# A change to a kernel

A Trainium2 kernel in raw Bass. Each change is traced through the code before it is run; then its result is given, and at the end why.

## The inputs

The reference program's inputs, by name, type and shape:

~~~text
L0_attn_x: float32 [4, 512, 128]
L0_attn_emb_weight: float32 [32, 16]
L0_attn_qkv_w: float32 [3072, 128]
L0_attn_o_w: float32 [128, 1024]
L0_ffn_router_w: float32 [160, 128]
L0_ffn_expert_bias: float32 [160]
L0_ffn_w_gate: float32 [160, 64, 128]
L0_ffn_w_down: float32 [160, 128, 64]
L0_ffn_w_gate_shared: float32 [64, 128]
L0_ffn_w_down_shared: float32 [128, 64]
L0_c: float32 [4, 128]
L0_wmod: float32 [128, 768]
~~~

## The kernel

This version passes the check below. Parts that the changes do not touch are left out, as marked.

~~~python
import math
from contextlib import ExitStack
import numpy as np
import concourse.bass as bass
from concourse import mybir
from concourse.alu_op_type import AluOpType as ALU
F32 = mybir.dt.float32
F32R = mybir.dt.float32r
ACT = mybir.ActivationFunctionType
AX = mybir.AxisListType
P = 128
B, S, D = 4, 512, 128
H, HD = 16, 64
NBUCKET, MAXDIST = 32, 128
E, I, TOPK = 160, 64, 8
ROUTED = 2.5
LN_EPS, SUM_EPS = 1e-5, 1e-9
T = B * S
QT = S // P
NT = T // P
HPAIRS = H // 2
UNITS = 2 * QT
EPAIRS = E // 2
STRIP = 2 * S - P
QKV = 3 * H * HD
HIGH, LOW = 0, 1
PASSES = ((HIGH, HIGH), (HIGH, LOW), (LOW, HIGH))
BANK_PROJ, BANK_S, BANK_T, BANK_O, BANK_Y = 0, 2, 4, 6, 7
BANK_ACC, BANK_G = 0, 4
ACT_COPIES = (0, 2, 4, 6)
SUMS_AFTER = 3
DEPTH = 4
HALF = T // 2
ROUND = 2 * DEPTH
LAG = 3
# ... lines 36 to 50 left out
def adaln_block(nc, x, emb, qkv_t, o_t, router_t, expert_bias, gate_t_in, down_t, gate_shared_t,
                down_shared_t, c_t, wmod, bucket_onehot, identity, out):
    tables = {False: transpose_users(HPAIRS + 2), True: transpose_users(HPAIRS)}
    NU = HPAIRS * (UNITS + 1)
    NA = HPAIRS * (len(ACT_COPIES) + 1)
    NV = NU - NA
    G = HPAIRS * UNITS
    PAIR_STACKED = 4 * 16
    STACKED = PAIR_STACKED * HPAIRS // 2
    bias_rows = nc.dram_tensor("bias_rows", [H, 2 * S], F32, kind="Internal").ap()
    comb_rows = nc.dram_tensor("comb_rows", [EPAIRS, 2, T], F32, kind="Internal").ap()
    ctx = ExitStack()
    with ctx:
        def sb(name, shape, dt=F32):
            return ctx.enter_context(nc.sbuf_tensor(name, shape, dt))
        def sem(name):
            return ctx.enter_context(nc.semaphore(name))
        ps = ctx.enter_context(nc.psum_tensor("ps", [P, 8, 512], F32))
        ident = sb("ident", [P, P])
        x_all = sb("x_all", [P, B, QT * D])
        wT = sb("wT", [P, 2, QKV], F32R)
        woT = sb("woT", [P, HPAIRS, D])
        hT = sb("hT", [P, B, 2, S], F32R)
        hcur = sb("hcur", [P, 2, S], F32R)
        strips = sb("strips", [P, H * STRIP])
        PT = sb("PT", [P, 2, 2 * QT * S])
        work = PT[:, :, :].rearrange("p a n -> p (a n)")
# ... lines 78 to 82 left out
        s_sb = sb("s_sb", [P, 2, S])
        prob = sb("prob", [P, 4, S])
# ... lines 85 to 91 left out
        modT = sb("modT", [P, 6, B])
        gate_t = sb("gate_t", [P, 2, B])
        cT = sb("cT", [P, B])
        cS = sb("cS", [P, B])
        stats = sb("stats", [P, NT, 6])
        mv = sb("mv", [P, NT, 2])
        std = sb("std", [P, NT])
        rstd = sb("rstd", [P, NT])
        routerT = sb("routerT", [P, E])
        wgsT = sb("wgsT", [P, I])
        wdsT = sb("wdsT", [I, D])
        ebias = sb("ebias", [1, E])
        ones = sb("ones", [1, P])
# ... lines 105 to 112 left out
        h2 = work[:, 0:2048].rearrange("p (c s) -> p c s", c=B)
        xn2 = work[:, 2048:4096].rearrange("p (n d) -> p n d", d=D)
        probs = work[:, 4096:4096 + NT * E].rearrange("p (n e) -> p n e", e=E)
        top8 = work[:, 6656:6784].rearrange("p (n k) -> p n k", k=TOPK)
        rest = work[:, 6784:6784 + QT * E].rearrange("p (n e) -> p n e", e=E)
        comb = work[:, 7424:7424 + QT * E].rearrange("p (n e) -> p n e", e=E)
        tsum = sb("tsum", [P, 2, NT])
        cb = strips[:, 0:DEPTH * T].rearrange("p (r t) -> p r t", r=DEPTH)
        combT = strips[:, 8192:8192 + T]
        combT2 = strips[0:E - P, 10240:10240 + T]
        w_in = strips[:, 12288:12288 + DEPTH * 2 * P].rearrange("p (r n) -> p r n", r=DEPTH)
# ... lines 124 to 126 left out
        weighted = work[:, 0:4 * HALF].rearrange("p (a n) -> p a n", n=HALF)
        h_high = stack[:, :, :, :, :].rearrange("p a b c s -> p (a b c s)").rearrange("p (a n) -> p a n", n=HALF)
        h_low = wT_flat[:, 2 * HALF:6 * HALF].rearrange("p (a n) -> p a n", n=HALF)
        hw = prob
        ld = {n: sem("ld_" + n) for n in ("ident", "c", "wmod", "emb", "onehot", "x", "qkv", "ow", "small",
                                          "row", "strips", "hcur")}
        sil_done, mod_mm, mod_done = sem("sil_done"), sem("mod_mm"), sem("mod_done")
        row_mm, row_out = sem("row_mm"), sem("row_out")
        grp_mm, grp_high, grp_used = sem("grp_mm"), sem("grp_high"), sem("grp_used")
        var_done, std_done, xn_done, full_done = sem("var_done"), sem("std_done"), sem("xn_done"), sem("full_done")
# ... lines 137 to 140 left out
        s_s, s_ttr, s_exp, s_t = sem("scores"), sem("biased"), sem("exped"), sem("transposed")
        s_ca, s_cd = sem("copied_by_act"), sem("copied_by_dve")
        s_v, s_vc, s_pv = sem("v_projected"), sem("v_copied"), sem("pv_done")
        s_rinv, s_wide, s_o = sem("rinv_done"), sem("rinv_widened"), sem("o_normed")
        s_ymm, s_yg, s_ytr, s_x2 = sem("y_added"), sem("y_gated"), sem("y_transposed"), sem("x_updated")
        s_lg, s_sig, s_comb, s_ctr, s_cev, s_cst = (sem("logits"), sem("sigmoid"), sem("combine"),
                                                    sem("comb_transposed"), sem("comb_copied"), sem("comb_stored"))
        s_sg, s_ss, s_sd = sem("shared_gate"), sem("shared_silu"), sem("shared_down")
        s_wi = [sem(f"weights_loaded{r}") for r in range(DEPTH)]
        s_cb = [sem(f"rows_loaded{r}") for r in range(DEPTH)]
        s_wh, s_w = sem("weights_high"), sem("weights_split")
        s_g, s_silu, s_mul, s_d = sem("gated"), sem("silu_done"), sem("weighted"), sem("down_done")
        s_hh, s_hl = sem("weighted_high"), sem("weighted_low")
        s_z, s_ztr, s_fin, s_out = sem("z_done"), sem("z_transposed"), sem("final"), sem("stored")
        X2_AHEAD = 1
        W_AHEAD, MUL_AHEAD = DEPTH, ROUND
        def copied(b, user, last):
            _, engine, count = tables[last][1][user]
            return (s_ca, b * NA + count) if engine == "act" else (s_cd, b * NV + count)
        def copy_unit(copy, n, u, number):
            head, qt = divmod(u, QT)
            dst = PT[:, n % 2, head * QT * S:(head + 1) * QT * S].rearrange("p (k s) -> p k s", s=S)
            return copy(dst[:, :, qt * P:(qt + 1) * P],
                        ps[:, BANK_T + number % 2, :].rearrange("p (k s) -> p k s", s=P))
        apart = sem("apart")
        block = ctx.enter_context(nc.Block())
        @block.sync
        def _(sp):
# ... lines 169 to 191 left out
            def stack_pair(b, n):
                par = n % 2
                if n >= 2:
                    sp.wait_ge(s_s, b * G + UNITS * (n - 1))
                    sp.sem_inc(apart, 1)
                projected = b * HPAIRS + (n + 1)
                halves = ((0, slice(0, HD), slice(HD, P)), (1, slice(HD, P), slice(0, HD)))
                sp.wait_ge(s_qkh, projected)
                sp.sem_inc(apart, 1)
                for head, own, _ in halves:
                    sp.dma_start(stack[own, par, head, :, :].bitcast(F32),
                                 qkH[own, :, :].bitcast(F32)).then_inc(s_stack[par], 16)
                sp.wait_ge(s_qkl, projected)
                sp.sem_inc(apart, 1)
                for head, own, other in halves:
                    sp.dma_start(stack[other, par, head, :, :].bitcast(F32),
                                 qk[own, 2 * par:6:5 - 2 * par, :].bitcast(F32)).then_inc(s_stack[par], 16)
            for n in range(3):
                stack_pair(0, n)
            with sp.Fori(0, B - 1) as b:
                for n in range(2, HPAIRS + 2):
                    if n == HPAIRS - 1:
                        sp.wait_ge(s_v, b * (HPAIRS // 2) + HPAIRS // 2)
                        sp.sem_inc(apart, 1)
                        sp.dma_start(hcur[:, :, :].bitcast(F32), hT[:, bass.ds(b + 1, 1), :, :].rearrange(
                            "p o l s -> p (o l) s").bitcast(F32)).then_inc(ld["hcur"], 16)
                    stack_pair(b, n + 1)
            for n in range(2, HPAIRS - 1):
                stack_pair(B - 1, n + 1)
            sp.wait_ge(s_cev, 2 * B)
            flat = comb_rows.rearrange("n two t -> (n two) t")
            sp.dma_start(flat[0:P, :], combT).then_inc(s_cst, 16)
            sp.dma_start(flat[P:E, :], combT2).then_inc(s_cst, 16)
            def load_pair(i, r):
                sp.wait_ge(s_w, i * DEPTH + (r + 1))
                sp.sem_inc(apart, 1)
                sp.dma_start(w_in[:, r, 0:P], gate_t_in[:, bass.ds(i * (DEPTH * P) + r * P, P)]).then_inc(s_wi[r], 16)
                sp.dma_start(w_in[:, r, P:2 * P], down_t[bass.ds(i * (DEPTH * P) + r * P, P), :]).then_inc(s_wi[r], 16)
                sp.wait_ge(s_mul, i * ROUND + 2 * (r + 1))
                sp.sem_inc(apart, 1)
                for half in range(2):
                    row = comb_rows[bass.ds(i * DEPTH + r, 1), half, :]
                    sp.dma_start(cb[half * I:(half + 1) * I, r, :], row.broadcast_to([I, T])).then_inc(s_cb[r], 16)
            sp.wait_ge(s_cst, 32)
            with sp.Fori(0, EPAIRS // DEPTH) as i:
                for r in range(DEPTH):
                    load_pair(i, r)
            for b in range(B):
                sp.wait_ge(s_fin, b + 1)
                sp.dma_start(out[b].rearrange("(t p) d -> p t d", p=P),
                             x_all[:, b, :].rearrange("p (t d) -> p t d", d=D)).then_inc(s_out, 16)
            sp.wait_ge(s_out, 16 * B)
        @block.tensor
        def _(pe):
# ... lines 246 to 298 left out
            def bank_for(b, user, final):
                users, table = tables[final]
                number = table[user][0]
                if number >= 2:
                    pe.wait_ge(*copied(b, users[number - 2], final))
                return BANK_T + number % 2
            def transpose_probs(b, n, u, final):
                pe.wait_ge(s_exp, b * G + (UNITS * n + u + 1))
                bank = bank_for(b, ("T", n, u), final)
                for kb in range(QT):
                    last = nc.tensor.transpose(ps[:, bank, kb * P:(kb + 1) * P],
                                               prob[:, u % 4, kb * P:(kb + 1) * P], ident[:, :])
                last.then_inc(s_t, 1)
# ... lines 312 to 327 left out
            def spread_sums(b, n, final):
                pe.wait_ge(s_wide, b * HPAIRS + (n + 1))
                bank = bank_for(b, ("R", n, 0), final)
                for qt in range(QT):
                    last = nc.tensor.transpose(ps[:, bank, qt * P:(qt + 1) * P], rinv_wide[:, qt, :], ident[:, :])
                last.then_inc(s_t, 1)
            def project_out(b, n):
                hp = n % HPAIRS
                pe.wait_ge(s_o, b * HPAIRS + (n + 1))
                if hp == 0:
                    pe.wait_ge(s_x2, b + (n // HPAIRS + X2_AHEAD))
                nc.tensor.matmul(ps[:, BANK_Y, :], woT[:, hp, :], oT[:, n % 2, :], start=hp == 0,
                                 stop=hp == HPAIRS - 1, skip_group_check=True).then_inc(s_ymm, 1)
            def transpose_y(b):
                pe.wait_ge(s_yg, b + 1)
                for t in range(QT):
                    last = nc.tensor.transpose(ps[:, BANK_Y, t * P:(t + 1) * P], yT[:, t * P:(t + 1) * P], ident[:, :])
                last.then_inc(s_ytr, 1)
            def pair(b, n, final=False):
                def ahead(u):
                    if not (final and n == HPAIRS - 1 and u >= UNITS):
                        scores(b, n + u // UNITS, u % UNITS)
                ahead(2)
                if n >= 2:
                    project_out(b, n - 2)
                transpose_probs(b, n, 0, final)
                ahead(3)
                if n >= 1:
                    attend(b, n - 1, 0, final)
                if not (final and n == HPAIRS - 1):
                    project_qk(b, n + 1)
                transpose_probs(b, n, 1, final)
                ahead(4)
                transpose_probs(b, n, 2, final)
                if n >= 1:
                    attend(b, n - 1, 1, final)
                ahead(5)
                if n >= 1:
                    attend(b, n - 1, 2, final)
                transpose_probs(b, n, 3, final)
                if n >= 1:
                    spread_sums(b, n - 1, final)
                ahead(6)
                transpose_probs(b, n, 4, final)
                if n % 2 == 0:
                    project_v(b, n)
                ahead(7)
                if n == HPAIRS + 1:
                    transpose_y(b)
                transpose_probs(b, n, 5, final)
                if n >= 1:
                    attend(b, n - 1, 3, final)
                ahead(8)
                transpose_probs(b, n, 6, final)
                ahead(9)
                transpose_probs(b, n, 7, final)
# ... lines 384 to 403 left out
            transpose_y(B - 1)
            pe.wait_ge(s_ttr, B * G)
            for b in range(B):
                pe.wait_ge(xn_done, B + b + 1)
                for t in range(QT):
                    last = nc.tensor.transpose(ps[:, BANK_S + b, t * P:(t + 1) * P], xn2[:, QT * b + t, :], ident[:, :])
                last.then_inc(grp_mm, 1)
            pe.wait_ge(ld["small"], 64)
            for n in range(NT):
                b = n // QT
                pe.wait_ge(full_done, B + b + 1)
                if n >= 2:
                    pe.wait_ge(s_sig, n - 1)
                nc.tensor.matmul(ps[:, BANK_O + n % 2, 0:E], h2[:, b, (n % QT) * P:(n % QT + 1) * P], routerT[:, :],
                                 start=True, stop=False)
                nc.tensor.matmul(ps[:, BANK_O + n % 2, 0:E], ones[0:1, :], ebias[0:1, :], start=False,
                                 stop=True).then_inc(s_lg, 1)
            for b in range(B):
                pe.wait_ge(s_comb, b + 1)
                pe.wait_ge(grp_used, 2 * B)
                if b >= 1:
                    pe.wait_ge(s_cev, 2 * b)
                for t in range(QT):
                    nc.tensor.transpose(ps[:, BANK_S, t * P:(t + 1) * P], comb[:, t, 0:P], ident[:, :])
                for t in range(QT):
                    last = nc.tensor.transpose(ps[0:E - P, BANK_S + 1, t * P:(t + 1) * P], comb[:, t, P:E], ident[:, :])
                last.then_inc(s_ctr, 1)
            for b in range(B):
                if b >= 2:
                    pe.wait_ge(s_ss, b - 1)
                nc.tensor.matmul(ps[0:I, BANK_G + b % 2, :], wgsT[:, :], h2[:, b, :], start=True,
                                 stop=True).then_inc(s_sg, 1)
            pe.wait_ge(s_cev, 2 * B)
            for b in range(B):
                pe.wait_ge(s_ss, b + 1)
                last = nc.tensor.matmul(ps[:, BANK_ACC + b, :], wdsT[:, :], hw[0:I, b, :], start=True, stop=False,
                                        skip_group_check=True)
            last.then_inc(s_sd, 1)
            def product(bank, weights, rows, start, stop):
                for k, (a, m) in enumerate(PASSES):
                    for c in range(2):
                        last = nc.tensor.matmul(ps[:, bank + c, :], weights(a), rows(m, c), start=start and k == 0,
                                                stop=stop and k == 2, skip_group_check=True)
                return last
            def gate(i, k):
                r, half = divmod(k, 2)
                return product(BANK_G + 2 * half, lambda a: w_parts[:, r, a, 0:P],
                               lambda m, c: hT[:, 2 * half + c, m, :], True, True)
            def down(k, stop):
                k = k % ROUND
                r, half = divmod(k, 2)
                ring = (h_high, h_low)
                return product(BANK_ACC + 2 * half, lambda a: w_parts[:, r, a, P:2 * P],
                               lambda m, c: ring[m][:, k % 4, c * S:(c + 1) * S], False, stop)
            def round_of(i, first):
                for k in range(ROUND):
                    r, half = divmod(k, 2)
                    if half == 0:
                        pe.wait_ge(s_w, i * DEPTH + (r + 1 + W_AHEAD))
                    if not (first and k < 2):
                        pe.wait_ge(s_silu, i * ROUND + (k - 1))
                    gate(i, k).then_inc(s_g, 1)
                    if not (first and k < LAG):
                        pe.wait_ge(s_hl, i * ROUND + (k + 1 - LAG))
                        down(k - LAG, False).then_inc(s_d, 1)
            rounds = EPAIRS // DEPTH
            pe.wait_ge(s_ss, B)
            round_of(0, True)
            with pe.Fori(1, rounds) as i:
                round_of(i, False)
            for k in range(LAG, 0, -1):
                pe.wait_ge(s_hl, rounds * ROUND + 1 - k)
                down(-k, k <= 2).then_inc(s_d, 1)
            for b in range(B):
# ... lines 478 to 485 left out
        def _(act):
# ... lines 487 to 489 left out
            for half in range(2):
                nc.scalar.copy(row_sb[:, half * 512:(half + 1) * 512], ps[0:H, BANK_PROJ + half, :]).then_inc(row_out, 1)
            act.wait_ge(ld["qkv"], 16)
            for k in range(6):
                nc.scalar.mul(wT[:, HIGH, k * 512:(k + 1) * 512], qkv_in[:, k * 512:(k + 1) * 512],
                              HD ** -0.5 if k < 2 else 1.0).then_inc(w_high, 1)
            act.wait_ge(var_done, 1)
            nc.scalar.activation(std[:, :], mv[:, :, 1], ACT.Sqrt).then_inc(std_done, 1)
            for b in range(B):
                act.wait_ge(full_done, b + 1)
                nc.scalar.copy(hT[:, b, HIGH, :], s_sb[:, b % 2, :]).then_inc(grp_high, 1)
            def qk_high(b, n):
                act.wait_ge(s_qk, b * HPAIRS + (n + 1))
                if n >= 1:
                    act.wait_ge(s_stack[(n - 1) % 2], b * STACKED + PAIR_STACKED * ((n - 1) // 2 + 1))
                nc.scalar.copy(qkH[:, :, :], ps[:, BANK_PROJ:BANK_PROJ + 2, :]).then_inc(s_qkh, 1)
            def exponential(b, n, u):
                act.wait_ge(s_ttr, b * G + (UNITS * n + u + 1))
                nc.scalar.activation(prob[:, u % 4, :], s_sb[:, u % 2, :], ACT.Exp, bias=nmax[:, u % 4:u % 4 + 1],
                                     scale=-1.0, accum_out=rsum[:, n % 2, u:u + 1]).then_inc(s_exp, 1)
            def copy_probs(b, n, u):
                number, _, _ = tables[False][1]["T", n, u]
                act.wait_ge(s_t, b * NU + (number + 1))
                if u == ACT_COPIES[0] and n >= 2:
                    act.wait_ge(s_pv, b * HPAIRS + (n - 1))
                copy_unit(nc.scalar.copy, n, u, number).then_inc(s_ca, 1)
            def widen_sums(b, n):
                act.wait_ge(s_rinv, b * HPAIRS + (n + 1))
                nc.scalar.copy(rinv_wide[:, :, :].rearrange("p q (h d) -> p q h d", h=2),
                               rinv[:, n % 2, :].rearrange("p (h q o) -> p q h o", h=2, o=1).broadcast_to(
                                   [P, QT, 2, HD])).then_inc(s_wide, 1)
            def copy_sums(b, n, final):
                number, _, _ = tables[final][1]["R", n, 0]
                act.wait_ge(s_t, b * NU + (number + 1))
                if n >= 1:
                    act.wait_ge(s_o, b * HPAIRS + n)
                if n == HPAIRS:
                    act.wait_ge(s_ytr, b + 1)
                nc.scalar.copy(r_sb[:, :], ps[:, BANK_T + number % 2, :]).then_inc(s_ca, 1)
            def copy_v(b, n):
                act.wait_ge(s_v, b * (HPAIRS // 2) + (n // 2 + 1))
                nc.scalar.copy(v_sb[:, (n // 2) % 2, :, :].rearrange("p t n -> p (t n)"),
                               ps[:, BANK_PROJ:BANK_PROJ + 2, :].rearrange("p k n -> p (k n)")).then_inc(s_vc, 1)
            def pair(b, n, final=False):
                def ahead(u):
                    if not (final and n == HPAIRS - 1 and u >= UNITS):
                        exponential(b, n + u // UNITS, u % UNITS)
                ahead(2)
                ahead(3)
                copy_probs(b, n, 0)
                if not (final and n == HPAIRS - 1):
                    qk_high(b, n + 1)
                copy_probs(b, n, 2)
                ahead(4)
                if n >= 1:
                    widen_sums(b, n - 1)
                ahead(5)
                if n >= 1:
                    copy_sums(b, n - 1, final)
                ahead(6)
                copy_probs(b, n, 4)
                if n % 2 == 0:
                    copy_v(b, n)
                ahead(7)
                copy_probs(b, n, 6)
                ahead(8)
                ahead(9)
# ... lines 557 to 565 left out
                pair(B - 1, n, True)
            widen_sums(B - 1, HPAIRS - 1)
            copy_sums(B - 1, HPAIRS - 1, True)
            act.wait_ge(var_done, 2)
            nc.scalar.activation(std[:, :], mv[:, :, 1], ACT.Sqrt).then_inc(std_done, 1)
            for b in range(B):
                act.wait_ge(full_done, B + b + 1)
                nc.scalar.copy(hT[:, b, HIGH, :], h2[:, b, :]).then_inc(grp_high, 1)
            for n in range(NT):
                act.wait_ge(s_lg, n + 1)
                nc.scalar.activation(probs[:, n, :], ps[:, BANK_O + n % 2, 0:E], ACT.Sigmoid).then_inc(s_sig, 1)
            for b in range(B):
                act.wait_ge(s_sg, b + 1)
                nc.scalar.activation(hw[0:I, b, :], ps[0:I, BANK_G + b % 2, :], ACT.Silu).then_inc(s_ss, 1)
            def weights_high(i, r):
                act.wait_ge(s_wi[r], i * 32 + 32)
                nc.scalar.copy(w_parts[:, r, HIGH, :], w_in[:, r, :]).then_inc(s_wh, 1)
            def product_high(i, k):
                act.wait_ge(s_mul, i * ROUND + (k + 1 + MUL_AHEAD))
                nc.scalar.copy(h_high[:, k % 4, :], weighted[:, k % 4, :]).then_inc(s_hh, 1)
            def round_of(i, first, final):
                for k in range(ROUND):
                    r, half = divmod(k, 2)
                    act.wait_ge(s_g, i * ROUND + (k + 1))
                    if not (first and k < 2):
                        act.wait_ge(s_mul, i * ROUND + (k - 1 + MUL_AHEAD))
                    nc.scalar.activation(silu[:, k % 2, :], ps[:, BANK_G + 2 * half:BANK_G + 2 * half + 2, :].rearrange(
                        "p c s -> p (c s)"), ACT.Silu).then_inc(s_silu, 1)
                    if not (first and k == 0):
                        product_high(i, k - 1)
                    if half == 1 and not (final and r >= DEPTH - 2):
                        weights_high(i + (r + 2) // DEPTH, (r + 2) % DEPTH)
# ... lines 598 to 606 left out
        def _(dve):
            steps = [0]
            def then(ins):
                steps[0] += 1
                ins.then_inc(dve_step, 1)
                dve.wait_ge(dve_step, steps[0])
            nc.vector.memset(ones[:, :], 1.0)
            def layer_norm(which, dst):
                for n in range(NT):
                    last = nc.vector.bn_stats(stats[:, n, :], x_all[:, n // QT, (n % QT) * D:(n % QT + 1) * D])
                then(last)
                for n in range(NT):
                    last = nc.vector.bn_aggr(mv[:, n, :], stats[:, n, :])
                then(last)
                nc.vector.tensor_scalar_add(mv[:, :, 1], mv[:, :, 1], LN_EPS).then_inc(var_done, 1)
                dve.wait_ge(std_done, which + 1)
                then(nc.vector.reciprocal(rstd[:, :], std[:, :]))
                for n in range(NT):
                    last = nc.vector.tensor_scalar(dst[:, n, :], x_all[:, n // QT, (n % QT) * D:(n % QT + 1) * D],
                                                   mv[:, n, 0:1], rstd[:, n:n + 1], ALU.subtract, ALU.mult)
                    if n % QT == QT - 1:
                        last.then_inc(xn_done, 1)
            dve.wait_ge(ld["x"], 16)
            layer_norm(0, xn)
            for k in range(6):
                dve.wait_ge(w_high, k + 1)
                nc.vector.scalar_tensor_tensor(
                    out=wT[:, LOW, k * 512:(k + 1) * 512], in0=qkv_in[:, k * 512:(k + 1) * 512],
                    scalar=HD ** -0.5 if k < 2 else 1.0, in1=wT[:, HIGH, k * 512:(k + 1) * 512].bitcast(F32),
                    op0=ALU.mult, op1=ALU.subtract).then_inc(w_split, 1)
            dve.wait_ge(mod_mm, 1)
            then(nc.vector.tensor_copy(modT[:, :, :].rearrange("p j b -> p (j b)"), ps[:, BANK_O, 0:6 * B]))
            for j in (1, 4):
                then(nc.vector.tensor_scalar_add(modT[:, j, :], modT[:, j, :], 1.0))
            for j in (2, 5):
# ... lines 642 to 645 left out
                then(nc.vector.scalar_tensor_tensor(out=modT[:, j, :], in0=gate_t[:, 0, :], scalar=-1.0,
                                                    in1=gate_t[:, 1, :], op0=ALU.add, op1=ALU.mult))
            nc.vector.tensor_scalar_add(gate_t[:, 0, :], modT[:, 0, :], 0.0).then_inc(mod_done, 1)
            def modulate(b, dst, shift, first):
                bank = BANK_S + b
                dve.wait_ge(grp_mm, first + b + 1)
                nc.vector.tensor_scalar(dst, ps[:, bank, :], modT[:, shift + 1, b:b + 1], modT[:, shift, b:b + 1],
                                        ALU.mult, ALU.add).then_inc(full_done, 1)
                dve.wait_ge(grp_high, first + b + 1)
                nc.vector.tensor_tensor(hT[:, b, LOW, :], dst, hT[:, b, HIGH, :].bitcast(F32),
                                        ALU.subtract).then_inc(grp_used, 1)
            for b in range(B):
                modulate(b, s_sb[:, b % 2, :], 0, 0)
            nc.vector.memset(gate_t[:, 1, 1:2], 0.0).then_inc(s_x2, X2_AHEAD)
            def qk_low(b, n):
                dve.wait_ge(s_qkh, b * HPAIRS + (n + 1))
                if n >= 2:
                    dve.wait_ge(s_s, b * G + UNITS * (n - 1))
                nc.vector.tensor_tensor(qkL[:, n % 2, :, :], ps[:, BANK_PROJ:BANK_PROJ + 2, :],
                                        qkH[:, :, :].bitcast(F32), ALU.subtract).then_inc(s_qkl, 1)
            def add_bias(b, n, u):
                head, qt = divmod(u, QT)
# ... lines 668 to 678 left out
            def copy_probs(b, n, u):
                number, _, _ = tables[False][1]["T", n, u]
                dve.wait_ge(s_t, b * NU + (number + 1))
                if u == 1 and n >= 2:
                    dve.wait_ge(s_pv, b * HPAIRS + (n - 1))
                copy_unit(nc.vector.tensor_copy, n, u, number).then_inc(s_cd, 1)
            def invert_sums(b, n):
                dve.wait_ge(s_exp, b * G + UNITS * (n + 1))
                nc.vector.reciprocal(rinv[:, n % 2, :], rsum[:, n % 2, :]).then_inc(s_rinv, 1)
            def normalise(b, n, final):
                dve.wait_ge(s_pv, b * HPAIRS + (n + 1))
                dve.wait_ge(*copied(b, ("R", n, 0), final))
                if n >= 2:
                    dve.wait_ge(s_ymm, b * HPAIRS + (n - 1))
                nc.vector.tensor_tensor(oT[:, n % 2, :], ps[:, BANK_O, :], r_sb[:, :], ALU.mult).then_inc(s_o, 1)
            def gate_y(b):
                dve.wait_ge(s_ymm, b * HPAIRS + HPAIRS)
                nc.vector.tensor_scalar(yT[:, :], ps[:, BANK_Y, :], modT[:, 2, bass.ds(b, 1)], None,
                                        ALU.mult).then_inc(s_yg, 1)
            def update_x(b):
                dve.wait_ge(s_ytr, b + 1)
                x_b = x_all[:, bass.ds(b, 1), :].rearrange("p o n -> p (o n)")
                nc.vector.tensor_tensor(x_b, x_b, ps[:, BANK_Y, :], ALU.add).then_inc(s_x2, 1)
            def pair(b, n, final=False):
                def ahead(u):
                    if not (final and n == HPAIRS - 1 and u >= UNITS):
                        add_bias(b, n + u // UNITS, u % UNITS)
                ahead(3)
                copy_probs(b, n, 1)
                ahead(4)
                if n == HPAIRS + 1:
                    gate_y(b)
                if not (final and n == HPAIRS - 1):
                    qk_low(b, n + 1)
                if n >= 1:
                    invert_sums(b, n - 1)
                ahead(5)
                copy_probs(b, n, 3)
                ahead(6)
                ahead(7)
                copy_probs(b, n, 5)
                if n == HPAIRS + 1:
                    update_x(b)
                ahead(8)
                if n >= 1:
                    normalise(b, n - 1, final)
                ahead(9)
                copy_probs(b, n, 7)
                ahead(10)
# ... lines 728 to 739 left out
            normalise(B - 1, HPAIRS - 1, True)
            gate_y(B - 1)
            update_x(B - 1)
            dve.wait_ge(s_x2, B + X2_AHEAD)
            layer_norm(1, xn2)
            for b in range(B):
                modulate(b, h2[:, b, :], 3, B)
            for b in range(B):
                dve.wait_ge(s_sig, QT * (b + 1))
                for t in range(QT):
                    last = nc.vector.max(top8[:, QT * b + t, :], probs[:, QT * b + t, :])
                then(last)
                if b >= 1:
                    dve.wait_ge(s_ctr, b)
                for t in range(QT):
                    nc.vector.match_replace(rest[:, t, :], top8[:, QT * b + t, :], probs[:, QT * b + t, :], 0.0)
                then(nc.vector.tensor_reduce(tsum[:, 0, QT * b:QT * (b + 1)], top8[:, QT * b:QT * (b + 1), :], AX.X, ALU.add))
                then(nc.vector.tensor_scalar_add(tsum[:, 0, QT * b:QT * (b + 1)], tsum[:, 0, QT * b:QT * (b + 1)], SUM_EPS))
                then(nc.vector.reciprocal(tsum[:, 1, QT * b:QT * (b + 1)], tsum[:, 0, QT * b:QT * (b + 1)]))
                then(nc.vector.tensor_tensor(comb[:, :, :], probs[:, QT * b:QT * (b + 1), :], rest[:, :, :], ALU.subtract))
                for t in range(QT):
                    last = nc.vector.tensor_scalar(comb[:, t, :], comb[:, t, :], tsum[:, 1, QT * b + t:QT * b + t + 1],
                                                   ROUTED, ALU.mult, ALU.mult)
                last.then_inc(s_comb, 1)
                dve.wait_ge(s_ctr, b + 1)
                nc.vector.tensor_copy(combT[:, b * S:(b + 1) * S], ps[:, BANK_S, :]).then_inc(s_cev, 1)
                nc.vector.tensor_copy(combT2[:, b * S:(b + 1) * S], ps[0:E - P, BANK_S + 1, :]).then_inc(s_cev, 1)
            nc.vector.memset(gate_t[:, 1, 2:3], 0.0).then_inc(s_mul, MUL_AHEAD)
            nc.vector.memset(gate_t[:, 1, 3:4], 0.0).then_inc(s_w, W_AHEAD)
            def weights_low(i, r):
                dve.wait_ge(s_wh, i * DEPTH + (r + 1))
                nc.vector.tensor_tensor(w_parts[:, r, LOW, :], w_in[:, r, :], w_parts[:, r, HIGH, :].bitcast(F32),
                                        ALU.subtract).then_inc(s_w, 1)
            def product_low(i, k):
                dve.wait_ge(s_hh, i * ROUND + (k + 1))
                nc.vector.tensor_tensor(h_low[:, k % 4, :], weighted[:, k % 4, :], h_high[:, k % 4, :].bitcast(F32),
                                        ALU.subtract).then_inc(s_hl, 1)
            def round_of(i, first, final):
                for k in range(ROUND):
                    r, half = divmod(k, 2)
                    if half == 0:
                        dve.wait_ge(s_cb[r], i * 32 + 32)
                    dve.wait_ge(s_silu, i * ROUND + (k + 1))
                    if not (first and k < 4):
                        dve.wait_ge(s_hl, i * ROUND + (k - 3))
                    nc.vector.tensor_tensor(weighted[:, k % 4, :], silu[:, k % 2, :],
                                            cb[:, r, half * HALF:(half + 1) * HALF], ALU.mult).then_inc(s_mul, 1)
                    if not (first and k == 0):
                        product_low(i, k - 1)
                    if half == 1 and not (final and r >= DEPTH - 2):
                        weights_low(i + (r + 2) // DEPTH, (r + 2) % DEPTH)
# ... lines 791 to 821 left out
_LAYOUT = {
# ... lines 823 to 835 left out
def kernel(**inputs):
# ... lines 837 to 843 left out
    for name, a in given:
        arrays[f"in_{name}"] = a
        args.append(nc.dram_tensor(f"in_{name}", a.shape, mybir.dt.from_np(a.dtype), kind="ExternalInput").ap())
    out = nc.dram_tensor("out_block", (B, S, D), F32, kind="ExternalOutput").ap()
# ... lines 848 to 851 left out
~~~

## The check

Each version is built for the chip and then run in the instruction-level simulator with its race detector on. The run must end, and the outputs must be finite and agree with the reference within bounds. A version can fail by a data race, a semaphore race, a deadlock, NaN or inf, wrong values, a read of memory that it has not written, or a refusal by the build. The simulator fills memory that was never written with NaN and refuses most reads of bytes that still belong to an earlier tile.

## Change 1, to the kernel above

~~~diff
--- before.py
+++ after.py
@@ -114,9 +114,8 @@
         xn2 = work[:, 2048:4096].rearrange("p (n d) -> p n d", d=D)
         probs = work[:, 4096:4096 + NT * E].rearrange("p (n e) -> p n e", e=E)
         top8 = work[:, 6656:6784].rearrange("p (n k) -> p n k", k=TOPK)
-        rest = work[:, 6784:6784 + QT * E].rearrange("p (n e) -> p n e", e=E)
-        comb = work[:, 7424:7424 + QT * E].rearrange("p (n e) -> p n e", e=E)
         tsum = sb("tsum", [P, 2, NT])
+        comb = strips[:, 0:NT * E].rearrange("p (n e) -> p n e", e=E)
         cb = strips[:, 0:DEPTH * T].rearrange("p (r t) -> p r t", r=DEPTH)
         combT = strips[:, 8192:8192 + T]
         combT2 = strips[0:E - P, 10240:10240 + T]
@@ -127,6 +126,9 @@
         weighted = work[:, 0:4 * HALF].rearrange("p (a n) -> p a n", n=HALF)
         h_high = stack[:, :, :, :, :].rearrange("p a b c s -> p (a b c s)").rearrange("p (a n) -> p a n", n=HALF)
         h_low = wT_flat[:, 2 * HALF:6 * HALF].rearrange("p (a n) -> p a n", n=HALF)
+        router_parts = hcur[:, 0, 0:2 * E].rearrange("p (m e) -> p m e", m=2)
+        ebias_parts = hcur[0:1, 1, 0:2 * E].rearrange("p (m e) -> p m e", m=2)
+        ones_high = hcur[0:1, 1, 2 * E:2 * E + P]
         hw = prob
         ld = {n: sem("ld_" + n) for n in ("ident", "c", "wmod", "emb", "onehot", "x", "qkv", "ow", "small",
                                           "row", "strips", "hcur")}
@@ -143,6 +145,7 @@
         s_v, s_vc, s_pv = sem("v_projected"), sem("v_copied"), sem("pv_done")
         s_rinv, s_wide, s_o = sem("rinv_done"), sem("rinv_widened"), sem("o_normed")
         s_ymm, s_yg, s_ytr, s_x2 = sem("y_added"), sem("y_gated"), sem("y_transposed"), sem("x_updated")
+        s_rh, s_rl, s_kept = sem("router_high"), sem("router_split"), sem("top_kept")
         s_lg, s_sig, s_comb, s_ctr, s_cev, s_cst = (sem("logits"), sem("sigmoid"), sem("combine"),
                                                     sem("comb_transposed"), sem("comb_copied"), sem("comb_stored"))
         s_sg, s_ss, s_sd = sem("shared_gate"), sem("shared_silu"), sem("shared_down")
@@ -153,7 +156,6 @@
         s_hh, s_hl = sem("weighted_high"), sem("weighted_low")
         s_z, s_ztr, s_fin, s_out = sem("z_done"), sem("z_transposed"), sem("final"), sem("stored")
         X2_AHEAD = 1
-        W_AHEAD, MUL_AHEAD = DEPTH, ROUND
         def copied(b, user, last):
             _, engine, count = tables[last][1][user]
             return (s_ca, b * NA + count) if engine == "act" else (s_cd, b * NV + count)
@@ -218,24 +220,33 @@
                     stack_pair(b, n + 1)
             for n in range(2, HPAIRS - 1):
                 stack_pair(B - 1, n + 1)
-            sp.wait_ge(s_cev, 2 * B)
-            flat = comb_rows.rearrange("n two t -> (n two) t")
-            sp.dma_start(flat[0:P, :], combT).then_inc(s_cst, 16)
-            sp.dma_start(flat[P:E, :], combT2).then_inc(s_cst, 16)
-            def load_pair(i, r):
-                sp.wait_ge(s_w, i * DEPTH + (r + 1))
-                sp.sem_inc(apart, 1)
-                sp.dma_start(w_in[:, r, 0:P], gate_t_in[:, bass.ds(i * (DEPTH * P) + r * P, P)]).then_inc(s_wi[r], 16)
-                sp.dma_start(w_in[:, r, P:2 * P], down_t[bass.ds(i * (DEPTH * P) + r * P, P), :]).then_inc(s_wi[r], 16)
-                sp.wait_ge(s_mul, i * ROUND + 2 * (r + 1))
-                sp.sem_inc(apart, 1)
+            def load_weights(i, r):
+                at = i * (DEPTH * P) + r * P
+                sp.dma_start(w_in[:, r, 0:P], gate_t_in[:, bass.ds(at, P)]).then_inc(s_wi[r], 16)
+                sp.dma_start(w_in[:, r, P:2 * P], down_t[bass.ds(at, P), :]).then_inc(s_wi[r], 16)
+            def load_rows(i, r):
                 for half in range(2):
                     row = comb_rows[bass.ds(i * DEPTH + r, 1), half, :]
                     sp.dma_start(cb[half * I:(half + 1) * I, r, :], row.broadcast_to([I, T])).then_inc(s_cb[r], 16)
-            sp.wait_ge(s_cst, 32)
-            with sp.Fori(0, EPAIRS // DEPTH) as i:
+            sp.wait_ge(s_ttr, B * G)
+            for r in range(DEPTH):
+                load_weights(0, r)
+            flat = comb_rows.rearrange("n two t -> (n two) t")
+            for b in range(B):
+                sp.wait_ge(s_cev, 2 * (b + 1))
+                sp.dma_start(flat[0:P, b * S:(b + 1) * S], combT[:, b * S:(b + 1) * S]).then_inc(s_cst, 16)
+                sp.dma_start(flat[P:E, b * S:(b + 1) * S], combT2[:, b * S:(b + 1) * S]).then_inc(s_cst, 16)
+            sp.wait_ge(s_cst, 32 * B)
+            for r in range(DEPTH):
+                load_rows(0, r)
+            with sp.Fori(0, EPAIRS // DEPTH - 1) as i:
                 for r in range(DEPTH):
-                    load_pair(i, r)
+                    sp.wait_ge(s_w, i * DEPTH + (r + 1))
+                    sp.sem_inc(apart, 1)
+                    load_weights(i + 1, r)
+                    sp.wait_ge(s_mul, i * ROUND + 2 * (r + 1))
+                    sp.sem_inc(apart, 1)
+                    load_rows(i + 1, r)
             for b in range(B):
                 sp.wait_ge(s_fin, b + 1)
                 sp.dma_start(out[b].rearrange("(t p) d -> p t d", p=P),
@@ -408,37 +419,43 @@
                 for t in range(QT):
                     last = nc.tensor.transpose(ps[:, BANK_S + b, t * P:(t + 1) * P], xn2[:, QT * b + t, :], ident[:, :])
                 last.then_inc(grp_mm, 1)
+            pe.wait_ge(s_rl, 2)
+            for b in range(B):
+                pe.wait_ge(grp_used, B + b + 1)
+                if b >= 2:
+                    pe.wait_ge(s_sig, 2 * (b - 1))
+                for t in range(QT):
+                    logits = ps[:, (BANK_PROJ, BANK_O)[b % 2] + t // 2, (t % 2) * E:(t % 2 + 1) * E]
+                    for k, (a, m) in enumerate(PASSES):
+                        nc.tensor.matmul(logits, hT[:, b, a, t * P:(t + 1) * P], router_parts[:, m, :],
+                                         start=k == 0, stop=False)
+                    for m in range(2):
+                        last = nc.tensor.matmul(logits, ones_high, ebias_parts[0:1, m, :], start=False, stop=m == 1)
+                    if t % 2 == 1:
+                        last.then_inc(s_lg, 1)
             pe.wait_ge(ld["small"], 64)
-            for n in range(NT):
-                b = n // QT
-                pe.wait_ge(full_done, B + b + 1)
-                if n >= 2:
-                    pe.wait_ge(s_sig, n - 1)
-                nc.tensor.matmul(ps[:, BANK_O + n % 2, 0:E], h2[:, b, (n % QT) * P:(n % QT + 1) * P], routerT[:, :],
-                                 start=True, stop=False)
-                nc.tensor.matmul(ps[:, BANK_O + n % 2, 0:E], ones[0:1, :], ebias[0:1, :], start=False,
-                                 stop=True).then_inc(s_lg, 1)
-            for b in range(B):
-                pe.wait_ge(s_comb, b + 1)
-                pe.wait_ge(grp_used, 2 * B)
-                if b >= 1:
-                    pe.wait_ge(s_cev, 2 * b)
-                for t in range(QT):
-                    nc.tensor.transpose(ps[:, BANK_S, t * P:(t + 1) * P], comb[:, t, 0:P], ident[:, :])
-                for t in range(QT):
-                    last = nc.tensor.transpose(ps[0:E - P, BANK_S + 1, t * P:(t + 1) * P], comb[:, t, P:E], ident[:, :])
-                last.then_inc(s_ctr, 1)
+            pe.wait_ge(s_sig, 2 * B)
             for b in range(B):
                 if b >= 2:
                     pe.wait_ge(s_ss, b - 1)
-                nc.tensor.matmul(ps[0:I, BANK_G + b % 2, :], wgsT[:, :], h2[:, b, :], start=True,
+                nc.tensor.matmul(ps[0:I, BANK_O + b % 2, :], wgsT[:, :], h2[:, b, :], start=True,
                                  stop=True).then_inc(s_sg, 1)
-            pe.wait_ge(s_cev, 2 * B)
             for b in range(B):
                 pe.wait_ge(s_ss, b + 1)
                 last = nc.tensor.matmul(ps[:, BANK_ACC + b, :], wdsT[:, :], hw[0:I, b, :], start=True, stop=False,
                                         skip_group_check=True)
             last.then_inc(s_sd, 1)
+            for b in range(B):
+                pe.wait_ge(s_comb, b + 1)
+                if b >= 2:
+                    pe.wait_ge(s_cev, 2 * (b - 1))
+                bank = (BANK_T, BANK_O)[b % 2]
+                for t in range(QT):
+                    nc.tensor.transpose(ps[:, bank, t * P:(t + 1) * P], comb[:, QT * b + t, 0:P], ident[:, :])
+                for t in range(QT):
+                    last = nc.tensor.transpose(ps[0:E - P, bank + 1, t * P:(t + 1) * P], comb[:, QT * b + t, P:E],
+                                               ident[:, :])
+                last.then_inc(s_ctr, 1)
             def product(bank, weights, rows, start, stop):
                 for k, (a, m) in enumerate(PASSES):
                     for c in range(2):
@@ -459,7 +476,7 @@
                 for k in range(ROUND):
                     r, half = divmod(k, 2)
                     if half == 0:
-                        pe.wait_ge(s_w, i * DEPTH + (r + 1 + W_AHEAD))
+                        pe.wait_ge(s_w, i * DEPTH + (r + 1))
                     if not (first and k < 2):
                         pe.wait_ge(s_silu, i * ROUND + (k - 1))
                     gate(i, k).then_inc(s_g, 1)
@@ -467,7 +484,7 @@
                         pe.wait_ge(s_hl, i * ROUND + (k + 1 - LAG))
                         down(k - LAG, False).then_inc(s_d, 1)
             rounds = EPAIRS // DEPTH
-            pe.wait_ge(s_ss, B)
+            pe.wait_ge(s_cev, 2 * B)
             round_of(0, True)
             with pe.Fori(1, rounds) as i:
                 round_of(i, False)
@@ -497,7 +514,7 @@
             nc.scalar.activation(std[:, :], mv[:, :, 1], ACT.Sqrt).then_inc(std_done, 1)
             for b in range(B):
                 act.wait_ge(full_done, b + 1)
-                nc.scalar.copy(hT[:, b, HIGH, :], s_sb[:, b % 2, :]).then_inc(grp_high, 1)
+                nc.scalar.copy(hT[:, b, HIGH, :], prob[:, b, :]).then_inc(grp_high, 1)
             def qk_high(b, n):
                 act.wait_ge(s_qk, b * HPAIRS + (n + 1))
                 if n >= 1:
@@ -568,27 +585,46 @@
             copy_sums(B - 1, HPAIRS - 1, True)
             act.wait_ge(var_done, 2)
             nc.scalar.activation(std[:, :], mv[:, :, 1], ACT.Sqrt).then_inc(std_done, 1)
+            act.wait_ge(ld["small"], 64)
+            nc.scalar.copy(router_parts[:, HIGH, :], routerT[:, :])
+            nc.scalar.copy(ebias_parts[0:1, HIGH, :], ebias[0:1, :])
+            nc.scalar.copy(ones_high, ones[0:1, :]).then_inc(s_rh, 1)
             for b in range(B):
                 act.wait_ge(full_done, B + b + 1)
                 nc.scalar.copy(hT[:, b, HIGH, :], h2[:, b, :]).then_inc(grp_high, 1)
-            for n in range(NT):
+            for n in range(2 * B):
+                b, j = divmod(n, 2)
                 act.wait_ge(s_lg, n + 1)
-                nc.scalar.activation(probs[:, n, :], ps[:, BANK_O + n % 2, 0:E], ACT.Sigmoid).then_inc(s_sig, 1)
+                nc.scalar.activation(probs[:, 2 * n:2 * n + 2, :].rearrange("p n e -> p (n e)"),
+                                     ps[:, (BANK_PROJ, BANK_O)[b % 2] + j, 0:2 * E], ACT.Sigmoid).then_inc(s_sig, 1)
             for b in range(B):
                 act.wait_ge(s_sg, b + 1)
-                nc.scalar.activation(hw[0:I, b, :], ps[0:I, BANK_G + b % 2, :], ACT.Silu).then_inc(s_ss, 1)
+                nc.scalar.activation(hw[0:I, b, :], ps[0:I, BANK_O + b % 2, :], ACT.Silu).then_inc(s_ss, 1)
+            def copy_comb(b):
+                act.wait_ge(s_ctr, b + 1)
+                bank = (BANK_T, BANK_O)[b % 2]
+                nc.scalar.copy(combT[:, b * S:(b + 1) * S], ps[:, bank, :]).then_inc(s_cev, 1)
+                nc.scalar.copy(combT2[:, b * S:(b + 1) * S], ps[0:E - P, bank + 1, :]).then_inc(s_cev, 1)
+            for b in range(B):
+                act.wait_ge(s_kept, b + 1)
+                for t in range(QT * b, QT * (b + 1)):
+                    last = nc.scalar.activation(comb[:, t, :], comb[:, t, :], ACT.Copy, scale=tsum[:, 1, t:t + 1])
+                last.then_inc(s_comb, 1)
+                if b >= 1:
+                    copy_comb(b - 1)
+            copy_comb(B - 1)
             def weights_high(i, r):
                 act.wait_ge(s_wi[r], i * 32 + 32)
                 nc.scalar.copy(w_parts[:, r, HIGH, :], w_in[:, r, :]).then_inc(s_wh, 1)
             def product_high(i, k):
-                act.wait_ge(s_mul, i * ROUND + (k + 1 + MUL_AHEAD))
+                act.wait_ge(s_mul, i * ROUND + (k + 1))
                 nc.scalar.copy(h_high[:, k % 4, :], weighted[:, k % 4, :]).then_inc(s_hh, 1)
             def round_of(i, first, final):
                 for k in range(ROUND):
                     r, half = divmod(k, 2)
                     act.wait_ge(s_g, i * ROUND + (k + 1))
                     if not (first and k < 2):
-                        act.wait_ge(s_mul, i * ROUND + (k - 1 + MUL_AHEAD))
+                        act.wait_ge(s_mul, i * ROUND + (k - 1))
                     nc.scalar.activation(silu[:, k % 2, :], ps[:, BANK_G + 2 * half:BANK_G + 2 * half + 2, :].rearrange(
                         "p c s -> p (c s)"), ACT.Silu).then_inc(s_silu, 1)
                     if not (first and k == 0):
@@ -611,13 +647,14 @@
                 ins.then_inc(dve_step, 1)
                 dve.wait_ge(dve_step, steps[0])
             nc.vector.memset(ones[:, :], 1.0)
+            def statistics(b):
+                for t in range(QT):
+                    last = nc.vector.bn_stats(stats[:, QT * b + t, :], x_all[:, b, t * D:(t + 1) * D])
+                then(last)
+                for t in range(QT):
+                    last = nc.vector.bn_aggr(mv[:, QT * b + t, :], stats[:, QT * b + t, :])
+                return last
             def layer_norm(which, dst):
-                for n in range(NT):
-                    last = nc.vector.bn_stats(stats[:, n, :], x_all[:, n // QT, (n % QT) * D:(n % QT + 1) * D])
-                then(last)
-                for n in range(NT):
-                    last = nc.vector.bn_aggr(mv[:, n, :], stats[:, n, :])
-                then(last)
                 nc.vector.tensor_scalar_add(mv[:, :, 1], mv[:, :, 1], LN_EPS).then_inc(var_done, 1)
                 dve.wait_ge(std_done, which + 1)
                 then(nc.vector.reciprocal(rstd[:, :], std[:, :]))
@@ -627,6 +664,8 @@
                     if n % QT == QT - 1:
                         last.then_inc(xn_done, 1)
             dve.wait_ge(ld["x"], 16)
+            for b in range(B):
+                then(statistics(b))
             layer_norm(0, xn)
             for k in range(6):
                 dve.wait_ge(w_high, k + 1)
@@ -647,15 +686,18 @@
                                                     in1=gate_t[:, 1, :], op0=ALU.add, op1=ALU.mult))
             nc.vector.tensor_scalar_add(gate_t[:, 0, :], modT[:, 0, :], 0.0).then_inc(mod_done, 1)
             def modulate(b, dst, shift, first):
-                bank = BANK_S + b
                 dve.wait_ge(grp_mm, first + b + 1)
-                nc.vector.tensor_scalar(dst, ps[:, bank, :], modT[:, shift + 1, b:b + 1], modT[:, shift, b:b + 1],
+                nc.vector.tensor_scalar(dst, ps[:, BANK_S + b, :], modT[:, shift + 1, b:b + 1], modT[:, shift, b:b + 1],
                                         ALU.mult, ALU.add).then_inc(full_done, 1)
+            def modulated_low(b, src, first):
                 dve.wait_ge(grp_high, first + b + 1)
-                nc.vector.tensor_tensor(hT[:, b, LOW, :], dst, hT[:, b, HIGH, :].bitcast(F32),
+                nc.vector.tensor_tensor(hT[:, b, LOW, :], src, hT[:, b, HIGH, :].bitcast(F32),
                                         ALU.subtract).then_inc(grp_used, 1)
             for b in range(B):
-                modulate(b, s_sb[:, b % 2, :], 0, 0)
+                modulate(b, prob[:, b, :], 0, 0)
+                if b >= 1:
+                    modulated_low(b - 1, prob[:, b - 1, :], 0)
+            modulated_low(B - 1, prob[:, B - 1, :], 0)
             nc.vector.memset(gate_t[:, 1, 1:2], 0.0).then_inc(s_x2, X2_AHEAD)
             def qk_low(b, n):
                 dve.wait_ge(s_qkh, b * HPAIRS + (n + 1))
@@ -740,32 +782,33 @@
             normalise(B - 1, HPAIRS - 1, True)
             gate_y(B - 1)
             update_x(B - 1)
+            dve.wait_ge(s_rh, 1)
+            for low, high, full in ((router_parts[:, LOW, :], router_parts[:, HIGH, :], routerT[:, :]),
+                                    (ebias_parts[0:1, LOW, :], ebias_parts[0:1, HIGH, :], ebias[0:1, :])):
+                nc.vector.tensor_tensor(low, full, high.bitcast(F32), ALU.subtract).then_inc(s_rl, 1)
             dve.wait_ge(s_x2, B + X2_AHEAD)
+            for b in range(B):
+                then(statistics(b))
             layer_norm(1, xn2)
             for b in range(B):
                 modulate(b, h2[:, b, :], 3, B)
-            for b in range(B):
-                dve.wait_ge(s_sig, QT * (b + 1))
-                for t in range(QT):
-                    last = nc.vector.max(top8[:, QT * b + t, :], probs[:, QT * b + t, :])
+                if b >= 1:
+                    modulated_low(b - 1, h2[:, b - 1, :], B)
+            modulated_low(B - 1, h2[:, B - 1, :], B)
+            for b in range(B):
+                tiles = slice(QT * b, QT * (b + 1))
+                dve.wait_ge(s_sig, 2 * (b + 1))
+                for t in range(QT * b, QT * (b + 1)):
+                    last = nc.vector.max(top8[:, t, :], probs[:, t, :])
                 then(last)
-                if b >= 1:
-                    dve.wait_ge(s_ctr, b)
-                for t in range(QT):
-                    nc.vector.match_replace(rest[:, t, :], top8[:, QT * b + t, :], probs[:, QT * b + t, :], 0.0)
-                then(nc.vector.tensor_reduce(tsum[:, 0, QT * b:QT * (b + 1)], top8[:, QT * b:QT * (b + 1), :], AX.X, ALU.add))
-                then(nc.vector.tensor_scalar_add(tsum[:, 0, QT * b:QT * (b + 1)], tsum[:, 0, QT * b:QT * (b + 1)], SUM_EPS))
-                then(nc.vector.reciprocal(tsum[:, 1, QT * b:QT * (b + 1)], tsum[:, 0, QT * b:QT * (b + 1)]))
-                then(nc.vector.tensor_tensor(comb[:, :, :], probs[:, QT * b:QT * (b + 1), :], rest[:, :, :], ALU.subtract))
-                for t in range(QT):
-                    last = nc.vector.tensor_scalar(comb[:, t, :], comb[:, t, :], tsum[:, 1, QT * b + t:QT * b + t + 1],
-                                                   ROUTED, ALU.mult, ALU.mult)
-                last.then_inc(s_comb, 1)
-                dve.wait_ge(s_ctr, b + 1)
-                nc.vector.tensor_copy(combT[:, b * S:(b + 1) * S], ps[:, BANK_S, :]).then_inc(s_cev, 1)
-                nc.vector.tensor_copy(combT2[:, b * S:(b + 1) * S], ps[0:E - P, BANK_S + 1, :]).then_inc(s_cev, 1)
-            nc.vector.memset(gate_t[:, 1, 2:3], 0.0).then_inc(s_mul, MUL_AHEAD)
-            nc.vector.memset(gate_t[:, 1, 3:4], 0.0).then_inc(s_w, W_AHEAD)
+                for t in range(QT * b, QT * (b + 1)):
+                    nc.vector.match_replace(comb[:, t, :], top8[:, t, :], probs[:, t, :], 0.0)
+                then(nc.vector.tensor_reduce(tsum[:, 0, tiles], top8[:, tiles, :], AX.X, ALU.add))
+                then(nc.vector.tensor_scalar_add(tsum[:, 0, tiles], tsum[:, 0, tiles], SUM_EPS))
+                then(nc.vector.reciprocal(tsum[:, 1, tiles], tsum[:, 0, tiles]))
+                then(nc.vector.tensor_scalar(tsum[:, 1, tiles], tsum[:, 1, tiles], ROUTED, None, ALU.mult))
+                nc.vector.tensor_tensor(comb[:, tiles, :], probs[:, tiles, :], comb[:, tiles, :],
+                                        ALU.subtract).then_inc(s_kept, 1)
             def weights_low(i, r):
                 dve.wait_ge(s_wh, i * DEPTH + (r + 1))
                 nc.vector.tensor_tensor(w_parts[:, r, LOW, :], w_in[:, r, :], w_parts[:, r, HIGH, :].bitcast(F32),
~~~

### Trace

**1. The diff in order.**
- Views: `rest` goes. `comb` moves to `strips[:, 0:2560]`, 16 tiles of 160 columns. `router_parts`, `ebias_parts` and `ones_high` become views of `hcur`.
- Semaphores: `s_rh`, `s_rl` and `s_kept` are added. `W_AHEAD` and `MUL_AHEAD` go.
- Sync: the first weights load early, combine rows are stored per batch, and the loop loads round i+1.
- Tensor: router logits become F32R products in banks 0/1 and 6/7. Shared gate uses banks 6/7, combine transposes use 4/5 and 6/7, and `s_w` waits lose the offset.
- Scalar: `hT` HIGH is copied from `prob`. Router copies signal `s_rh`; sigmoid takes two tiles, and `comb` is scaled and evacuated here.
- Vector: `statistics` is split from `layer_norm`, `modulate` from `modulated_low`. `dve.wait_ge(s_rh, 1)` and the router split are added before the second norm; top-k works in `comb`.

**2. `comb` in `strips`.** Does the first `match_replace` overwrite live bias strips? Every `add_bias` is earlier on the same Vector queue, and Vector's own `dve_step` waits in `then`, on later Vector instructions, stand between them and `match_replace`. Later `cb` (columns 0:8192) covers `comb`. `load_rows(0, r)` follows `sp.wait_ge(s_cst, 32 * B)`, which needs `s_cev`, then `s_ctr`, so the transposes have read `comb` by then. `combT` begins at 8192, `w_in` at 12288; neither meets columns 0:2560. The overlap closes at `s_cst`.

**3. Sync counts.** `EPAIRS // DEPTH` is 80/4 = 20. Round 0 is loaded up front; the Fori runs i = 0..18 and loads rounds 1..19. For i = 0, r = 0, `load_weights(1, 0)` waits `s_w` ≥ 1, the count that `weights_low(0, 0)` gives after both parts have read `w_in`. `load_rows(1, 0)` waits `s_mul` ≥ 2, both products of r = 0. At i = 9, r = 2 the waits are 39 and 78; at i = 18, r = 3 they are 76 and 152. `s_wi[r]` gains 32 per round against `i * 32 + 32`. `s_cst` receives 8 DMAs of 16, which is 128 = 32·B, a full total. The first weight load waits `s_ttr` ≥ 4·64, so no strip is still being read.

**4. Removed offsets.** The old memsets gave 4 and 8 ahead. Now PE waits `i * DEPTH + (r + 1)`, the weights actually split. `product_high` waits `i * ROUND + (k + 1)`, the product k itself. The silu wait `k - 1` frees `silu[:, k % 2]`: at k = 2 it requires `s_mul` ≥ 1, product 0. These agree. The preamble and tail at 598 to 606 and 791 to 821 are left out.

**5. `prob` in the first modulation.** Four slots, b = 0..3, replace two. Vector writes slot b and Scalar reads it after `full_done` ≥ b + 1. `modulated_low(b)` waits `grp_high` ≥ b + 1. Could the first `exponential` overwrite a slot too early? It waits for `s_ttr`, which comes later on Vector than all `modulated_low` calls. Closed there.

**6. `hcur` reuse.** Who last reads `hcur`, and do the router copies come after it? The projections read it on PE. Scalar has passed `copy_sums(B - 1, HPAIRS - 1, True)`, whose `s_t` count comes from PE work after the last `project_v`. The Trainium skill's TensorE page states that matmuls start and end in program order, so those reads are over. The last DMA into `hcur` was for b + 1 = 3, before those projections. Width: 320 + 128 = 448 of 512 columns.

**7. The new `s_rh` handshake.** Who increments it, and what stands in front? Scalar, after the pairs:
`act.wait_ge(var_done, 2)`, then the Sqrt, then `act.wait_ge(ld["small"], 64)`, two copies and `nc.scalar.copy(ones_high, ones[0:1, :]).then_inc(s_rh, 1)`.
Vector, after `update_x(B - 1)`:
`dve.wait_ge(s_rh, 1)`, then two subtractions onto `s_rl`, `dve.wait_ge(s_x2, B + X2_AHEAD)`, `statistics`, and `layer_norm(1, xn2)`.
The only printed increment of `var_done` is inside `layer_norm`: `tensor_scalar_add(mv[:, :, 1], ...).then_inc(var_done, 1)`.

**8. Running the values.** `layer_norm(0, xn)` brings `var_done` to 1, and Scalar's first wait passes. The attention loops leave it at 1. Scalar reaches `var_done` ≥ 2 with value 1 and stops. Vector reaches `s_rh` ≥ 1 with value 0 and stops. Vector's second `var_done` increment lies behind its wait, and Scalar's `s_rh` increment lies behind its own. Could `statistics` increment it? It uses `then`, which touches `dve_step` only. Could another engine raise `s_rh`? The name is new, and its sole increment is the one quoted. The skill's page on PSUM calls the Scalar and Vector queues strict FIFO, so neither increment can overtake. The cycle stands on every schedule.

**9. What the others do then.** PE finishes attention and stops at `xn_done` ≥ B + 1, which `layer_norm(1, ...)` would give. Sync stores no rows because `s_cev` stays 0. Nothing external resolves the two waits.

**10. Remaining places.**
- Logits: each bank holds two tiles side by side. The t = 0 group ends before the t = 1 group's start clears bits, so no partial sum is lost.
- Banks 6/7: shared gate waits `s_sig` ≥ 2·B, so sigmoid has left them. For b = 1 the combine transposes reuse 6/7 after all `s_ss`.
- Banks 4/5: transposes follow `s_comb`, after `grp_used`, so modulation is done with them.
- Operands: Scalar and Vector read PSUM here, and GpSimd is not involved. `tsum` is a [P, 1] scale written before `s_kept`.

**11. Weighing.** No earlier fault appears in the printed startup and attention changes. The `s_rh`/`var_done` cycle is certain, reached right after the last `update_x`, before any router work. The later counts are consistent but are never reached. The forecast is a hang between Scalar and Vector.

Verdict before the run: it deadlocks (chance of passing: 3 in 100).

### Result

The version deadlocked.

~~~text
DeadlockException: Deadlock detected!
simulate(): machine quiescent with 61 timeline(s) still parked — deadlock:
  core 0 I-2574: parked on SemWait { wait: SyncWait { sync_type: semaphore, id: 122, ant_name: Some("xn_done"), wait_mode: sem_ge_imm, wait_value: Some(5), wait_reg: None }, receive_overhead_ns: 29 }
  core 0 I-298: parked on SemWait {
~~~

## Trying a fix

Steps 7 and 8 found this fault. The message's `xn_done` wait for 5 is PE's `B + b + 1` at b = 0, starved behind the `s_rh`/`var_done` cycle; I-298's wait is cut off. The repair moves `s_rh` before Scalar's `var_done` wait, keeping the early split.

~~~diff
--- before.py
+++ after.py
@@ -584,10 +584,10 @@
             widen_sums(B - 1, HPAIRS - 1)
             copy_sums(B - 1, HPAIRS - 1, True)
-            act.wait_ge(var_done, 2)
-            nc.scalar.activation(std[:, :], mv[:, :, 1], ACT.Sqrt).then_inc(std_done, 1)
             act.wait_ge(ld["small"], 64)
             nc.scalar.copy(router_parts[:, HIGH, :], routerT[:, :])
             nc.scalar.copy(ebias_parts[0:1, HIGH, :], ebias[0:1, :])
             nc.scalar.copy(ones_high, ones[0:1, :]).then_inc(s_rh, 1)
+            act.wait_ge(var_done, 2)
+            nc.scalar.activation(std[:, :], mv[:, :, 1], ACT.Sqrt).then_inc(std_done, 1)
             for b in range(B):
                 act.wait_ge(full_done, B + b + 1)
~~~

Scalar now raises `s_rh` without needing the second norm, so Vector can split the router and reach `var_done` = 2. The earlier copies into `hcur` still follow `copy_sums(B - 1, HPAIRS - 1, True)`, whose `s_t` wait puts PE's projections behind them. No count or space changes. The main risk is a fault in router, combine or expert code that the deadlock hid, above all against left-out views; the printed counts agree, so a pass is likely. Chance of passing: 82 in 100.

The patched version passed the check.

The run confirms that the new order removes the hang and that the code it hid passes in the simulator; the patched version was not run on a chip. The patch cures the fault with the Sqrt merely queued after the three copies, and gives up no part of the change. That `copy_sums` puts the reads of `hcur` in the past is likely, a guess at left-out projections. The printed lines show no second such cycle.

## Why change 1 failed

The deciding rule is from the code: two in-order streams cannot each keep the other's awaited increment behind their own wait. Before change 1 Scalar's `var_done` wait was safe: the router copies and `s_rh` did not exist, so Vector reached the second norm without them. A chip would hang too; the Trainium skill's page on debugging hangs lists an unsatisfiable set of semaphore waits as a cause.

The trace in hindsight. The forecast was right. Steps 7 and 8 decided it and hold, by quoting both waits and the increments behind them and running the values. Step 9 named the wait that the message prints. Step 4 left the preamble at 598 to 606 and the tail at 791 to 821 open. Step 6 rested partly on left-out lines, since the projections that read `hcur` are not printed; step 2 spoke for `add_bias`, whose body is mostly left out. The deadlock, met earlier, does not settle the counts and the use of the banks in steps 3, 4 and 10; the patched version, with only the Scalar order altered, supports them in the simulator.

To carry over. When a change adds a wait between in-order engines, list the instructions in front of the increment that it needs, and check that none of them waits, directly or through another engine, for an increment that the new wait now stands before.
